# A change to a kernel

A Trainium2 kernel in raw Bass. Each change is traced through the code before it is run; then its result is given, and at the end why.

## The inputs

From the reference program:

~~~python
kernel_name = 'mk_sandwich_d1_jaxref_r8_d59c61'
~~~

The reference program's inputs, by name, type and shape:

~~~text
L0_attn_inputs: float32 [2, 1024, 128]
L0_attn_ln1_g: float32 [128]
L0_attn_ln1_b: float32 [128]
L0_attn_Wq: float32 [128, 16, 8]
L0_attn_Wk: float32 [128, 16, 8]
L0_attn_Wv: float32 [128, 16, 8]
L0_attn_Whq: float32 [16, 8, 32]
L0_attn_Whk: float32 [16, 8, 32]
L0_attn_Wo: float32 [16, 8, 128]
L0_attn_ln2_g: float32 [128]
L0_attn_ln2_b: float32 [128]
L0_attn_W1: float32 [128, 512]
L0_attn_b1: float32 [512]
L0_attn_W2: float32 [512, 128]
L0_attn_b2: float32 [128]
L0_ffn_ln1_w: float32 [4, 128]
L0_ffn_ln2_w: float32 [4, 128]
L0_ffn_wq: float32 [4, 128, 1024]
L0_ffn_wk: float32 [4, 128, 256]
L0_ffn_wv: float32 [4, 128, 256]
L0_ffn_wo: float32 [4, 1024, 128]
L0_ffn_wr: float32 [4, 128, 8]
L0_ffn_wg: float32 [4, 8, 128, 256]
L0_ffn_wu: float32 [4, 8, 128, 256]
L0_ffn_wd: float32 [4, 8, 256, 128]
~~~

## The kernel

This version passes the check below. Parts that the changes do not touch are left out, as marked.

~~~python
from contextlib import ExitStack
import numpy as np
import concourse.bass as bass
from concourse import mybir
F32 = mybir.dt.float32
F32R = mybir.dt.float32r
BF16 = mybir.dt.bfloat16
ALU = mybir.AluOpType
ACT = mybir.ActivationFunctionType
AX = mybir.AxisListType
P = 128
B, SEQ, D = 2, 1024, 128
TPB = SEQ // P
NT = B * TPB
H1, F1, NB, MLP = 16, 8, 32, 512
HG = 4
NG1 = H1 // HG
MCH = MLP // P
CLUSTER = 0.1
L, NH, NKV, HD, FF, E = 4, 16, 4, 64, 256, 8
GQ = NH // NKV
WE = 2 * FF + 2 * D
TRI = [t * (t + 1) // 2 for t in range(TPB + 1)]
NEG = -1.0e9
CH = 512
NCH = SEQ // CH
TPC = TPB // NCH
HEADS = NKV * B
ROW = [n // 2 % B for n in range(HEADS)]
GROUP = [n // 4 * 2 + n % 2 for n in range(HEADS)]
FIRST = [ROW.index(b) for b in range(B)]
LAST = [HEADS - 1 - ROW[::-1].index(b) for b in range(B)]
WG = GQ * HD + 2 * HD
def max_pieces(t):
    keys = (t + 1) * P
    return [(h, w, k0, min(k0 + CH, keys)) for k0 in range(0, keys, CH) for w in (max(1, CH // (keys - k0)),)
            for h in range(0, GQ, w)]
PIECES = [sum(len(max_pieces(i)) for i in range(t)) for t in range(TPB + 1)]
N_MAX2 = PIECES[TPB]
N_MAXED = N_MAX2 + 1
def chunk_maxima(n, c):
    return [("M", n, t, m) for t in range(c * TPC, (c + 1) * TPC) for m in range(len(max_pieces(t)))]
def projections(n, c):
    return [("P", n, c, u) for u in range(3)]
EARLY = projections(0, 0) + [("W", j) for j in range(TPB // 2)] + projections(0, 1) + chunk_maxima(0, 0) + [("J", 0, 0)] + chunk_maxima(0, 1) + [("J", 0, 1)]
MAIN = projections(1, 0) + projections(1, 1)
# ... lines 47 to 52 left out
N_PAIR = MAIN.index(("M", 1, 0, 0))
BANK = {item: 6 + i % 2 for i, item in enumerate(EARLY)}
# ... lines 55 to 59 left out
UNITS = B * E * 4
EXPERTS = L * B * E
GATES = 4
NORMS = 4 * L
def unit(n):
    return n // UNITS, n // (UNITS // B) % B, n // 4 % E, n // 2 % 2, n % 2
STEPS = [(t, kt) for t in range(TPB) for kt in range(t + 1)]
def planned(plan, priority, handover, late=0, narrow="", switch=0, slack=None, ring=None, pairs=0):
    ring, held, taken = ring or {}, [None] * pairs, {}
    missing = {key: len(set(after)) for key, (_, after) in plan.items()}
    users = {}
    for key, (_, after) in plan.items():
        for a in set(after):
            users.setdefault(a, []).append(key)
    end, free, ready, order = {}, {}, {}, {engine: [] for engine in ("tensor", "scalar", "vector", "gpsimd", "sync", "land")}
    def passed(a, engine):
        return 0 if a[0] == engine or "land" in (a[0], engine) else handover + late * (a[0] == "tensor")
    def arrive(key):
        ready[key] = max([0] + [end[a] + passed(a, key[0]) for a in plan[key][1]])
    def vacant():
        free_at = [(max([0] + [end[a] + handover for a in ring.get(holder, ())]), i) for i, holder in enumerate(held)
                   if all(a in end for a in ring.get(holder, ()))]
        return min(free_at) if free_at else (float("inf"), None)
    def start(key):
        if key[0] == "land":
            return ready[key]
        before = order["tensor"][-1][0] if order["tensor"] else "S"
        turn = key[0] == "tensor" and (key[1][0] in narrow) != (before in narrow)
        return max(ready[key], free.get(key[0], 0) + switch * turn, vacant()[0] if key in ring else 0)
    chain, left = {}, {key: len(users.get(key, ())) for key in plan}
    open_ends = [key for key in plan if not left[key]]
    while open_ends:
        key = open_ends.pop()
        chain[key] = plan[key][0] + max([0] + [passed(key, user[0]) + chain[user] for user in users.get(key, ())])
        for a in set(plan[key][1]):
            left[a] -= 1
            if not left[a]:
                open_ends.append(a)
    def choice():
        if slack is None:
            return min(ready, key=lambda key: (start(key), priority.index(key[1][0])))
        first, engine = min((start(key), key[0]) for key in ready)
        near = [key for key in ready if key[0] == engine and start(key) <= first + slack.get(engine, 0)]
        return max(near, key=lambda key: chain[key] + first - start(key))
    for key in plan:
        if not missing[key]:
            arrive(key)
    while ready:
        key = choice()
        began = start(key)
        if key in ring:
            i = vacant()[1]
            taken[key[1]], held[i] = (i, held[i] and held[i][1]), key
        end[key] = free[key[0]] = began + plan[key][0]
        del ready[key]
        order[key[0]].append(key[1])
        for user in users.get(key, ()):
            missing[user] -= 1
            if not missing[user]:
                arrive(user)
    assert len(end) == len(plan)
    return (order, taken) if pairs else order
ROOTS = [(0, 0), (1, 0), (0, 1), (1, 1), (2, 0), (3, 0), (4, 0), (2, 1), (3, 1), (4, 1)]
PASSES = NG1 * B
STACKS = 3
def fills(n):
    return n // 2 * 33 + n % 2 * 18
def rooted(k, b):
    return ROOTS.index((k, b))
def chunked(k, c):
    return 2 * rooted(k, c // 2) + c % 2
def scaled(k, c):
    return chunked(k, c) - 2 * sum(kk == 3 for kk, _ in ROOTS[:rooted(k, c // 2)])
def opening_order():
    plan, last, ring = {}, {}, {}
    def stage(engine, name, cost, *after):
        kind = engine, name[0]
        plan[engine, name] = (cost, [a for a in after if a] + ([last[kind]] if kind in last and engine != "land" else []))
        last[kind] = engine, name
    def banks(name, *readers):
        ring["tensor", name] = list(readers)
    def centre(k, c, *ready):
        stage("vector", ("Na", k, c), 830, *ready)
        stage("vector", ("Nb", k, c), 700, ("vector", ("Na", k, c)))
        stage("scalar", ("Ns", k, c), 620, ("vector", ("Nb", k, c)), ("tensor", ("H", PASSES - 1, 0)) if k == 2 else None)
        stage("vector", ("Nv", k, c), 690, ("scalar", ("Ns", k, c)))
    def root(k, b):
        stage("scalar", ("Nd", k, b), 1500 + 1300 * (k > 1), ("vector", ("Nv", k, 2 * b + 1)))
        stage("vector", ("Ni", k, b), 200, ("scalar", ("Nd", k, b)))
    def scale(k, c):
        stage("scalar", ("Nm", k, c), 1100, ("vector", ("Ni", k, c // 2)))
    def turn(k, c):
        stage("tensor", ("NT", k, c), 520, ("scalar", ("Nm", k, c)))
        banks(("NT", k, c), ("vector", ("NX", k, c)))
        stage("vector", ("NX", k, c), 690, ("tensor", ("NT", k, c)), ("tensor", ("T", PASSES - 1, 1)) if k == 2 else None)
    for b in range(B):
# ... lines 156 to 165 left out
        for c in chunks:
# ... lines 167 to 174 left out
            banks(("VT", c), ("scalar", ("VC", c)))
            stage("scalar", ("VC", c), 620, ("tensor", ("VT", c)))
            stage("sync", ("QD", c), 2600, ("vector", ("QL", c)))
            stage("land", ("QD", c), 2500, ("sync", ("QD", c)))
    for p in range(PASSES):
        g, b = divmod(p, B)
        for s in range(2):
            fill = ("land", ("TD", p, 0) if s else ("TD", p - 1, 1)) if s or p else None
            stage("tensor", ("H", p, s), 1800, ("scalar", ("QC", 2 * b + 1)), ("tensor", ("T", p - 1, s)) if p else None)
            banks(("H", p, s), ("vector", ("HS", p, s)))
            stage("vector", ("HM", p, s), 1230, ("tensor", ("H", p, s)))
            stage("vector", ("HS", p, s), 1230, ("vector", ("HM", p, s)))
            stage("scalar", ("HE", p, s), 1150, ("vector", ("HS", p, s)))
            stage("vector", ("HR", p, s), 1230, ("scalar", ("HE", p, s)))
            stage("vector", ("HI", p, s), 250, ("vector", ("HR", p, s)))
            stage("gpsimd", ("HN", p, s), 2700, ("vector", ("HI", p, s)))
            stage("tensor", ("T", p, s), 1050, ("gpsimd", ("HN", p, s)), fill)
            banks(("T", p, s), ("scalar", ("TH", p, s)), ("vector", ("TL", p, s)))
            stage("scalar", ("TH", p, s), 1150, ("tensor", ("T", p, s)))
            stage("vector", ("TL", p, s), 1250, ("scalar", ("TH", p, s)))
            free = ("tensor", ("S", p - STACKS, N_S1 - 1)) if p >= STACKS else None
            stored = ("land", ("QD", 3 if p else 1))
            stage("sync", ("TD", p, s), 7000, ("scalar", ("TH", p, s)), free, stored)
            stage("sync", ("TE", p, s), 2500, ("vector", ("TL", p, s)), ("sync", ("TD", p, s)))
            stage("land", ("TD", p, s), 3500, ("sync", ("TE", p, s)))
        for c in range(2):
            for t in range(4):
                for h in range(HG):
                    stage("tensor", ("M", p, c, t, h), 450, ("land", ("TD", p, 1)))
                    banks(("M", p, c, t, h), ("vector", ("M", p, c, t, h)))
                    stage("vector", ("M", p, c, t, h), 1220, ("tensor", ("M", p, c, t, h)),
                          ("tensor", ("J", p - 2, c)) if p > 1 else None)
            stage("tensor", ("J", p, c), 150, ("vector", ("M", p, c, 3, HG - 1)))
            banks(("J", p, c), ("scalar", ("J", p, c)))
            stage("scalar", ("J", p, c), 250, ("tensor", ("J", p, c)), ("land", ("JR", p - 2, c)) if p > 1 else None)
            stage("sync", ("JR", p, c), 600, ("scalar", ("J", p, c)))
            stage("land", ("JR", p, c), 1900, ("sync", ("JR", p, c)))
        stage("gpsimd", ("F", p), 900, ("tensor", ("V", p - 2, 2 * TPB - 1)) if p > 1 else None, ("scalar", ("VC", 2 * b + 1)),
              ("vector", ("Nv", 1, 3)))
        for j in range(2 * TPB):
            c, kt = divmod(j, TPB)
            for h in range(HG):
                n = j * HG + h
                before = p * N_S1 + n
                old = divmod(before - 3, N_S1)
                stage("tensor", ("S", p, n), 225, ("land", ("JR", p, c)), ("scalar", ("S", *old)) if before > 2 else None,
                      ("tensor", ("QT", 3)), ("tensor", ("VT", 3)))
                used = divmod(p * 2 * TPB + j - 2, 2 * TPB)
                stage("scalar", ("S", p, n), 603, ("tensor", ("S", p, n)), ("tensor", ("V", *used)) if p or j > 1 else None)
# ... lines 224 to 233 left out
    for b in range(B):
# ... lines 235 to 246 left out
        for c in chunks:
# ... lines 248 to 250 left out
            for i in range(2):
                stage("tensor", ("U", c, i), 1750, ("vector", ("NX", 2, c)), ("land", ("W2",)))
                banks(("U", c, i), ("scalar", ("Re", c, i)))
                stage("scalar", ("Re", c, i), 1260, ("tensor", ("U", c, i)), ("tensor", ("Dn", c - 2)) if c > 1 else None)
# ... lines 255 to 257 left out
            centre(3, c, ("vector", ("Dx", c)))
        root(3, b)
        for c in chunks:
            stage("vector", ("R", c), 1100, ("vector", ("Ni", 3, b)), ("land", ("XR", b)))
            centre(4, c, ("vector", ("R", c)))
        root(4, b)
        for c in chunks:
            scale(4, c)
    kinds = ["R", "Dx", "Dn", "Re", "U", "B2", "Ax", "Wo", "Ac", "A", "Ni", "Nd", "NX", "NT", "Nm", "Nv", "Ns", "Nb", "Na", "X", "QT",
             "QC", "QH", "QL", "QD", "VT", "VC", "W2", "XR", "JR", "J", "D", "C", "F", "HI", "HN", "HR", "HS", "HM", "HE", "H", "T", "TL", "TH", "TD", "TE",
             "M", "V", "S"]
    return planned(plan, kinds, 150, 150, ("V",), 110, {"vector": 120, "tensor": 200}, ring, 2)
N_S1 = 2 * TPB * HG
OPENING, PAIR = opening_order()
def network_order():
    plan, last = {}, {}
    def stage(engine, name, cost, *after):
        kind = engine, name[0]
        plan[engine, name] = (cost, [a for a in after if a] + ([last[kind]] if kind in last and engine != "land" else []))
        last[kind] = engine, name
    def ring(l, item):
        free = BEFORE[item]
        if free:
            return [reader(l, free)]
        q = 4 * l
        if BANK[item] >= 4:
            q, h = q + (BANK[item] < 6), BANK[item] % 2
            return [("scalar", ("Nh", q, h)), ("vector", ("Nl", q, h))]
        return [("vector", ("Hf", UNITS * l - 1))] if l else []
    def reader(l, item):
        return ("scalar" if item[0] in "JW" else "vector", (item[0], l, *item[1:]))
    def norm(q, b, ready, old, banks):
        for h in range(2):
            stage("scalar", ("Ns", q, h), 560, ready, ("tensor", ("T", q - 1, 1)) if q else None)
        stage("vector", ("Nv", q), 1400, ("scalar", ("Ns", q, 1)))
        stage("scalar", ("Nd", q), 1500, ("vector", ("Nv", q)))
        stage("vector", ("Ni", q), 260, ("scalar", ("Nd", q)))
        for h in range(2):
            stage("scalar", ("Nm", q, h), 1150, ("vector", ("Ni", q)))
        for h in range(2):
            stage("tensor", ("T", q, h), 500, ("scalar", ("Nm", q, h)), *banks[h])
            stage("scalar", ("Nh", q, h), 690, ("tensor", ("T", q, h)), *old)
            stage("vector", ("Nl", q, h), 740, ("scalar", ("Nh", q, h)))
    def experts_done(l, b):
        g = B * l + b
        for c in range(2):
            stage("scalar", ("Yc", g, c), 630, ("tensor", ("Y", (g * E + E - 1) * 4 + 2 * c + 1)), ("tensor", ("T", min(4 * l + 3 + b, NORMS - 1), 1)),
                  ("tensor", ("Yt", g - 1, c)) if g else None)
            stage("tensor", ("Yt", g, c), 500, ("scalar", ("Yc", g, c)))
            stage("vector", ("Yx", g, c), 700, ("tensor", ("Yt", g, c)))
        stage("vector", ("Nc", 4 * (l + 1) + b), 950, ("vector", ("Yx", g, 1)))
    def weights(l):
        stage("sync", ("Aw", l), 4500, ("vector", ("Nc", 4 * l - 1)) if l else None)
        stage("land", ("Aw", l), 2500, ("sync", ("Aw", l)))
        stage("scalar", ("Wa", l), 2200, ("land", ("Aw", l)), ("tensor", ("G", B * l - 1)) if l else None)
        stage("vector", ("Wb", l), 2600, ("scalar", ("Wa", l)))
# ... lines 314 to 357 left out
    def attended_step(l, g):
        def step(g):
            return (l, g // TRI[TPB], *STEPS[g % TRI[TPB]])
        _, n, t, kt = step(g)
        T = n * TPB + t
        def back(engine, what, k):
            return (engine, (what, *step(g - k))) if g >= k else None
        def tile(engine, what, k):
            return (engine, (what, l, *divmod(T - k, TPB))) if T >= k else None
# ... lines 367 to 384 left out
    def route(l, b):
        g, q = B * l + b, 4 * l + 2 + b
        stage("tensor", ("G", g), 3400, ("vector", ("Nl", q, 1)), *z_free(l, 5 * b + 2))
        stage("vector", ("Ga", g), 800, ("tensor", ("G", g)), ("gpsimd", ("A", l, HEADS - 1, NCH - 1, 2)))
        stage("scalar", ("Ge", g), 1500, ("vector", ("Ga", g)))
        stage("vector", ("Gb", g), 3600, ("scalar", ("Ge", g)), ("tensor", ("Gt", g - 1, 1)) if g else None)
        for h in range(2):
            stage("tensor", ("Gt", g, h), 500, ("vector", ("Gb", g)), *z_free(l, 5 * b + 3 + h))
            stage("scalar", ("Gc", g, h), 630, ("tensor", ("Gt", g, h)), ("land", ("Gd", g - 1)) if g else None)
        stage("sync", ("Gd", g), 600, ("scalar", ("Gc", g, 1)))
        stage("land", ("Gd", g), 3000, ("sync", ("Gd", g)))
    def z_free(l, z):
        if z < 2:
            return [("scalar", ("J", l, HEADS - 1, 1))]
        b, z = divmod(z - 2, 5)
        g, q = B * l + b, 4 * l + 2 + b
        return ([("scalar", ("Nh", q, z)), ("vector", ("Nl", q, z))] if z < 2 else [("vector", ("Ga", g))] if z == 2
                else [("scalar", ("Gc", g, z - 3))])
# ... lines 403 to 468 left out
NETWORK = network_order()
def ds(i, n=1):
    return bass.ds(i, n)
class Norm:
    def __init__(self, sem, name, kind, eps, src, out, turned=None):
        self.square = None
        self.kind, self.eps, self.src, self.out, self.turned = kind, eps, src, out, turned
        self.vec, self.act, self.ten = sem(name + "_vec"), sem(name + "_act"), sem(name + "_ten")
        self.centred = 6 if kind == "ln" else 0
        self.var_ready = self.centred + 5
        self.out_ready = self.centred + 10
        self.steps_vec = self.out_ready + (4 if turned else 0)
        self.steps_act = 5
        self.steps_ten = 4 if turned else 0
    def full(self, c):
        return self.out_ready + c + 1
def program(nc, x_in, ln1_g, ln1_b, Wq, Wk, Wv, Whq, Whk, Wo, ln2_g, ln2_b, W1, b1, W2, b2,
            f_ln1, f_ln2, wq, wk, wv, wo, wr, wg, wu, wd, cos_in, sin_in, out):
    with ExitStack() as ctx:
        def sem(name):
            return ctx.enter_context(nc.semaphore(name))
        def sb(name, shape, dt=F32, where=ctx):
            return where.enter_context(nc.sbuf_tensor(name, shape, dt))
        psA = ctx.enter_context(nc.psum_tensor("psA", [P, 8, 512], F32))
# ... lines 493 to 513 left out
        s_const = sem("constants_made")
# ... lines 515 to 529 left out
        thi = sb("thi", [P, SEQ], F32R, where=first)
# ... lines 531 to 536 left out
        kst = [sb(f"kst_{i}", [P, HG, SEQ], F32R, where=first) for i in range(STACKS)]
        qst = [sb("qst_0", [P, 2, HG, 512], F32R, where=first)]
        def under(name, shape, dt, *tiles):
            below = ExitStack()
            used = [sb(n, shp, d, where=below) for n, shp, d in tiles]
            below.close()
            return used, sb(name, shape, dt, where=first)
# ... lines 544 to 556 left out
        qkd = nc.dram_tensor("query_key_halves", (2, 2, P, NT * P), F32, kind="Internal").ap()
# ... lines 558 to 606 left out
        qs1_0, square2 = over("qs1_0", [P, NCH, GQ, CH], F32R, [("square2", [P, NT, D], F32)])
        qs1_1, eh1, el1, gate = over("qs1_1", [P, NCH, GQ, CH], F32R, [("eh1", [P, WE], F32R)], [("el1", [P, WE], F32R)], [("gate", [P, GATES, 512], F32)])
        qs1 = [qs1_0, qs1_1]
        eh = [sb("eh0", [P, WE], F32R, where=second), eh1, eh2]
# ... lines 611 to 616 left out
        routing = nc.dram_tensor("routing_weights", (L * B, E, SEQ), F32, kind="Internal").ap()
        halves = nc.dram_tensor("expert_weight_halves", (E, 2, P, WE), F32, kind="Internal").ap()
        kept = nc.dram_tensor("outer_kept", (P, NT * D), F32, kind="Internal").ap()
        n7.square = square2
        s_na, s_nb, s_sq, s_vr, s_sd, s_ri, s_sc = (sem("chunk_mean"), sem("chunk_centred"), sem("chunk_squared"), sem("chunk_square_sums"),
                                                    sem("deviation"), sem("deviation_inverted"), sem("chunk_scaled"))
        s_ntn, s_xt = sem("chunk_turned"), sem("chunk_with_gain")
        s_qt, s_qc, s_qh, s_ql = sem("qk_in_psum"), sem("qk_copied"), sem("qk_high"), sem("qk_low")
        s_qd = [sem(f"qk_halves_in_dram_{b}") for b in range(B)]
        s_vt, s_vc = sem("values1_in_psum"), sem("values1_copied")
        s_lg, s_hm, s_hs, s_he = sem("cluster_logits"), sem("cluster_max"), sem("cluster_max_off"), sem("cluster_exp")
        s_hr, s_hv, s_hn = sem("cluster_sums"), sem("cluster_sums_inverted"), sem("cluster_normed")
        s_tt, s_th, s_tl, s_td = sem("cluster_turned"), sem("cluster_high"), sem("cluster_low"), sem("stacks1_filled")
        s_v32c, s_v32 = sem("v32_constants"), sem("v32_filled")
        s_m1, s_mx1, s_j1, s_jc1 = sem("max1_scores"), sem("max1_taken"), sem("max1_turned"), sem("max1_copied")
        s_jr = [[sem(f"max1_in_stack_{i}_{c}") for c in range(2)] for i in range(2)]
        s_qk1, s_ex1, s_pv1 = sem("scores1"), sem("exp1"), sem("pv1")
        s_oc1, s_ot1, s_on1 = sem("out1_copied"), sem("out1_turned"), sem("out1_normed")
        s_w2 = sem("mlp_weights_loaded")
        s_a1t, s_a1c, s_wo1, s_wo1x = sem("attn1_turned"), sem("attn1_copied"), sem("wo1_in_psum"), sem("wo1_added")
        s_up1, s_re1, s_dn1, s_b2, s_dx1 = sem("up1_in_psum"), sem("relu1"), sem("down1_in_psum"), sem("bias1_added"), sem("down1_added")
        s_r1, s_r2 = sem("outer1_updated"), sem("outer2_updated")
# ... lines 639 to 663 left out
        N_ROUTE = 19
        PV_FREE = 2 * TPB + 2
        N_CS2 = 8 + E + 5
        N_ATTN = HEADS * TRI[TPB]
        def half(t, b):
            return t[:, b * TPB:(b + 1) * TPB, :]
        def split(w):
            return w // (B * E) * E + w % E + 1
        def held(w):
            return (w % E + 2) % 3 if w // E % B else w % 2
        def reloads(w):
            return sum(held(v) == held(w) and v // E % B for v in range(w + 1))
        def clips(q):
            return max(q - 1, 0)
        def tiles(t, c):
            return t[:, 4 * c:4 * c + 4, :]
        def columns(t, c):
            return t[:, c * CH:(c + 1) * CH]
        def norm_source(k):
            return outer if k in (0, 4) else inner
        def norm_scratch(k, c):
            if k == 2:
                return columns(qT, c).rearrange("p (t d) -> p t d", t=4)
            return tiles(outer if k == 1 else inner, c)
        def pair(*item):
            i = PAIR[item][0]
            return psA[:, 4 + 2 * i:6 + 2 * i, :].rearrange("p a n -> p (a n)")
# ... lines 691 to 695 left out
            def done(ins):
                nonlocal k
                k += 1
                ins.then_inc(n.vec, 1)
            def own():
                v.wait_ge(n.vec, base + k)
# ... lines 702 to 723 left out
        def norm_scalar(a, n, run=0, start=()):
            base, vbase = run * n.steps_act, run * n.steps_vec
            x = n.src
            for s, value in start:
                a.wait_ge(s, value)
            for c in range(4):
                if n.kind == "ln":
                    a.wait_ge(n.vec, vbase + n.centred - 3 + c)
                    x = normed
                nc.scalar.activation(n.square[:, 4 * c:4 * c + 4, :], x[:, 4 * c:4 * c + 4, :], ACT.Square).then_inc(n.act, 1)
            a.wait_ge(n.vec, vbase + n.var_ready)
            nc.scalar.activation(std[:, :], veps[:, :], ACT.Sqrt).then_inc(n.act, 1)
        def z_bank(z):
            return 4 + z % 2
        def expert_bank(b, c):
            return (6 if b == 0 else 4) + c
        def turned_bank(q, h):
            return banks[z_bank(5 * (q % 2) + h) if q // 2 % 2 else expert_bank(q % 2, h)]
        block = ctx.enter_context(nc.Block())
        @block.sync
        def _(sp):
            def load_x(c):
                return sp.dma_start(tiles(outer, c), x_in[c // 2, c % 2 * CH:(c % 2 + 1) * CH, :].rearrange("(t p) d -> p t d", p=P))
# ... lines 747 to 752 left out
            for c in (2, 3):
                load_x(c).then_inc(s_x[c], 16)
            sp.wait_ge(s_const, 1)
            for i, w in enumerate((Whq, Whk)):
                for h in range(H1):
                    sp.dma_start(bd[h * F1:(h + 1) * F1, i, h * NB:(h + 1) * NB], w[h]).then_inc(s_w1, 16)
            def put(s, r, row, h, src):
                if s:
                    sp.dma_start(kst[r][row:row + NB, h, :].bitcast(F32), src.bitcast(F32)).then_inc(s_td, 16)
                else:
                    sp.dma_start(qst[r][row:row + NB, :, h, :].bitcast(F32), src.bitcast(F32).rearrange("f (c n) -> f c n", c=2)).then_inc(s_td, 16)
            for what, *i in OPENING["sync"]:
                if what == "QD":
                    c = i[0]
                    sp.wait_ge(s_qh, 2 * c + 2)
                    sp.wait_ge(s_ql, 2 * c + 2)
                    for s in range(2):
                        for k, t in enumerate((qkh, qkl)):
                            sp.dma_start(columns(qkd[s, k], c), columns(t[:, s, :], c).bitcast(F32)).then_inc(s_qd[c // 2], 16)
                elif what == "TD":
                    p, s = i
                    (g, b), r = divmod(p, B), p % STACKS
                    if p >= STACKS:
                        sp.wait_ge(s_qk1, (p - STACKS + 1) * N_S1)
                    else:
                        sp.wait_ge(s_qd[0], 128)
                        if p:
                            sp.wait_ge(s_qd[1], 128)
                    sp.wait_ge(s_th, 2 * p + s + 1)
                    for h in range(HG):
                        for row in ((0, 64) if s else (0, 32)):
                            put(s, r, row, h, thi[h * NB:(h + 1) * NB, :])
                    for j, k in enumerate((0, 1, 0) if s else (0, 0, 1)):
                        row = 96 + j * F1
                        src = qkd[s, k, g * HG * F1:(g + 1) * HG * F1, b * SEQ:(b + 1) * SEQ].rearrange("(h f) n -> f h n", h=HG)
                        if s:
                            sp.dma_start(kst[r][row:row + F1, :, :].bitcast(F32), src).then_inc(s_td, 16)
                        else:
                            for c in range(2):
                                sp.dma_start(qst[r][row:row + F1, c, :, :].bitcast(F32), src[:, :, c * CH:(c + 1) * CH]).then_inc(s_td, 16)
                elif what == "TE":
                    p, s = i
                    r = p % STACKS
                    sp.wait_ge(s_tl, 2 * p + s + 1)
                    for h in range(HG):
                        put(s, r, 32 if s else 64, h, tlo[h * NB:(h + 1) * NB, :])
                    if p == 0 and s == 1:
                        for l in range(L):
                            sp.dma_start(fcol[:, l:l + 1], f_ln1[l].rearrange("(d a) -> d a", a=1)).then_inc(s_w2, 16)
# ... lines 802 to 805 left out
                        sp.dma_start(b2r[:, :], b2.rearrange("(a d) -> a d", a=1).broadcast_to([P, D])).then_inc(s_w2, 16)
                elif what == "JR":
                    p, c = i
                    sp.wait_ge(s_jc1, 2 * p + c + 1)
                    sp.dma_start(qst[p % STACKS][120:121, c, :, :].bitcast(F32).rearrange("a h (t n) -> a (h t) n", t=4),
                                 mrow[p % 2][c][:, :].bitcast(F32)).then_inc(s_jr[p % 2][c], 16)
                elif what == "W2":
                    sp.wait_ge(s_lg, 2 * PASSES)
                    sp.dma_start(w_up, W1).then_inc(s_w2, 16)
                    sp.dma_start(w_dn, W2.rearrange("(c p) d -> p c d", p=P)).then_inc(s_w2, 16)
                elif what == "XR":
                    b = i[0]
# ... lines 818 to 825 left out
            for what, *i in NETWORK["sync"]:
# ... lines 827 to 872 left out
                elif what == "B":
# ... lines 874 to 876 left out
                    if k > 2:
                        sp.wait_ge(s_hw, 2 * (k - 2))
                    sp.dma_start(spread[:, k % 3, :], routing[B * l + b, e:e + 1, c * CH:(c + 1) * CH].broadcast_to([P, CH])).then_inc(s_wb[k % 3], 16)
                else:
                    l, n, c, *part = i
# ... lines 882 to 912 left out
        N_GAIN = 16 * (4 + 3)
        N_W1 = 16 * 2 * H1
        N_W2 = 16 * (2 * L + 2 + MCH + 2)
        N_AW = 16 * 9
        @block.gpsimd
        def _(g_):
            g = nc.gpsimd
            g_.sem_inc(s_su, 4)
            g.memset(bd[:, :, :], 0.0).then_inc(s_const, 1)
            g.memset(ident[:, :], 0.0).then_inc(s_cs1, 1)
            g_.wait_ge(s_cs1, 1)
            g.affine_select(out=ident[:, :], in_=ident[:, :], compare_op=ALU.not_equal, fill=1.0, base=0,
                            pattern=[[-1, P]], channel_multiplier=1).then_inc(s_const, 1)
            for k in range(2):
                g.memset(eps[:, k:k + 1], (1e-5, 1e-6)[k]).then_inc(s_const, 1)
            for r in range(STACKS):
                g_.wait_ge(s_const, 4 + r)
                g.memset(kst[r][96:P, :, :].bitcast(F32), 1.0).then_inc(s_const, 1)
            g_.wait_ge(s_const, 4 + STACKS)
            for what, *i in OPENING["gpsimd"]:
                if what == "HN":
                    p, s = i
                    g_.wait_ge(s_hv, 2 * p + s + 1)
                    f = feat[:, s, :].rearrange("p (x n) -> p x n", n=NB)
                    g.tensor_tensor(f, f, smr[:, s, :].unsqueeze(2).broadcast_to([P, TPB * HG, NB]), ALU.mult).then_inc(s_hn, 1)
                elif what == "F":
                    p = i[0]
                    g, b = nc.gpsimd, p % B
                    if p == 0:
                        g_.wait_ge(s_vr, chunked(1, 3) + 1)
                        g.memset(outer[:, :, :], 0.0).then_inc(s_v32c, 1)
                        g_.wait_ge(s_v32c, 1)
                        g.memset(v32[:, :, :, :, F1:F1 + 1], 1.0).then_inc(s_v32c, 1)
                        g_.wait_ge(s_v32c, 2)
                    if p > 1:
# ... lines 948 to 1015 left out
        def _(a):
            act = nc.scalar.activation
            a.sem_inc(s_ex, 4)
            for what, *i in OPENING["scalar"]:
# ... lines 1020 to 1025 left out
                elif what == "Nd":
                    k, b = i
                    j, hs = int(k in (1, 2)), slice(b * TPB, (b + 1) * TPB)
                    if (k, b) == (0, 0):
                        a.wait_ge(s_const, 4)
                    a.wait_ge(s_vr, 2 * rooted(k, b) + 2)
                    act(std[:, hs], vsum[:, hs], ACT.Sqrt, bias=eps[:, j:j + 1], scale=1.0 / D).then_inc(s_sd, 1)
# ... lines 1033 to 1039 left out
                elif what == "QC":
                    c = i[0]
                    a.wait_ge(s_qt, c + 1)
                    for s, t in enumerate((qT, kT)):
                        act(columns(t, c), columns(pair("QT", c), s), ACT.Copy).then_inc(s_qc, 1)
                elif what == "QH":
                    c = i[0]
                    a.wait_ge(s_qt, c + 1)
                    for s in range(2):
                        act(columns(qkh[:, s, :], c), columns(pair("QT", c), s), ACT.Copy, scale=1.0 if s else float(F1) ** -0.5).then_inc(s_qh, 1)
                elif what == "VC":
                    c = i[0]
                    a.wait_ge(s_vt, c + 1)
                    act(tiles(vtok, c).rearrange("p t n -> p (t n)"), columns(pair("VT", c), 0), ACT.Copy).then_inc(s_vc, 1)
                elif what == "HE":
                    p, s = i
                    a.wait_ge(s_hs, 2 * p + s + 1)
                    act(feat[:, s, :], feat[:, s, :], ACT.Exp).then_inc(s_he, 1)
                elif what == "TH":
                    p, s = i
                    a.wait_ge(s_tt, 2 * p + s + 1)
                    if p or s:
                        a.wait_ge(s_td, 16 * fills(2 * p + s))
                    act(thi[:, :], pair("T", p, s), ACT.Copy, scale=1.0 if s else CLUSTER).then_inc(s_th, 1)
                elif what == "J":
                    p, c = i
                    a.wait_ge(s_j1, 2 * p + c + 1)
                    if p > 1:
                        a.wait_ge(s_jr[p % 2][c], 16 * (p // 2))
                    act(mrow[p % 2][c][:, :], pair("J", p, c)[0:4 * HG, 0:P], ACT.Copy, scale=-1.0).then_inc(s_jc1, 1)
                elif what == "S":
                    p, n = i
                    j, h = divmod(n, HG)
                    n += p * N_S1
                    step = p * 2 * TPB + j
                    if n == 0:
                        a.wait_ge(s_qt, 4)
                        a.wait_ge(s_vt, 4)
                    a.wait_ge(s_qk1, n + 1)
                    if h == 0 and step > 1:
                        a.wait_ge(s_pv1, step - 1)
# ... lines 1081 to 1087 left out
                elif what == "Re":
# ... lines 1089 to 1092 left out
                    if c == 0 and i == 0:
                        a.wait_ge(s_qk1, (PASSES - 2) * N_S1)
                        a.wait_ge(s_w2, N_W2)
                    for m in range(2 * i, 2 * i + 2):
# ... lines 1097 to 1101 left out
            for what, *i in NETWORK["scalar"]:
# ... lines 1103 to 1182 left out
                elif what == "Gc":
                    g, h = i
                    a.wait_ge(s_ct, 2 * g + h + 1)
                    if g:
                        a.wait_ge(s_gd, 16 * g)
                    act(wrow[:, h * CH:(h + 1) * CH], banks[z_bank(5 * (g % B) + 3 + h)][0:E, :], ACT.Copy).then_inc(s_cth, 1)
                elif what == "Eh":
                    w = i[0]
# ... lines 1191 to 1207 left out
                elif what == "Yc":
# ... lines 1209 to 1211 left out
                    if g:
                        a.wait_ge(s_yt, 2 * (g - 1) + c + 1)
                    act(nbc[:, c * CH:(c + 1) * CH], banks[expert_bank(g % B, c)], ACT.Copy).then_inc(s_yc, 1)
            norm_scalar(a, n7, 0)
        @block.tensor
        def _(t_):
# ... lines 1218 to 1220 left out
            def read(item):
                before = PAIR[item][1]
                if before is None:
                    return
                what, *i = before
                if what == "NT":
                    t_.wait_ge(s_xt, 4 * (i[0] == 2) + i[1] + 1)
                elif what == "QT":
                    t_.wait_ge(s_qc, 2 * i[0] + 2)
                    t_.wait_ge(s_qh, 2 * i[0] + 2)
                    t_.wait_ge(s_ql, 2 * i[0] + 2)
                elif what == "VT":
                    t_.wait_ge(s_vc, i[0] + 1)
                elif what == "H":
                    t_.wait_ge(s_hs, 2 * i[0] + i[1] + 1)
                elif what == "T":
                    t_.wait_ge(s_th, 2 * i[0] + i[1] + 1)
                    t_.wait_ge(s_tl, 2 * i[0] + i[1] + 1)
                elif what == "M":
                    p, c, t, h = i
                    t_.wait_ge(s_mx1, ((2 * p + c) * 4 + t) * HG + h + 1)
                elif what == "J":
                    t_.wait_ge(s_jc1, 2 * i[0] + i[1] + 1)
                elif what == "C":
                    t_.wait_ge(s_on1, 2 * (2 * i[0] + i[1] + 1))
                elif what == "A":
                    t_.wait_ge(s_a1c, i[0] + 1)
                elif what == "Wo":
                    t_.wait_ge(s_wo1x, i[0] + 1)
                elif what == "U":
                    t_.wait_ge(s_re1, 2 * i[0] + i[1] + 1)
                else:
                    t_.wait_ge(s_dx1, i[0] + 1)
            def turn4(dst, src, first_tile):
                for i in range(4):
                    ins = nc.tensor.transpose(dst[:, i * P:(i + 1) * P], src[:, first_tile + i, :], ident[:, :])
                return ins
            t_.wait_ge(s_const, 2)
            for what, *i in OPENING["tensor"]:
                if what == "NT":
# ... lines 1261 to 1280 left out
                elif what == "H":
# ... lines 1282 to 1287 left out
                    for t in range(TPB):
                        T = b * TPB + t
# ... lines 1290 to 1292 left out
                elif what == "T":
                    p, s = i
                    t_.wait_ge(s_hn, 2 * p + s + 1)
                    read(("T", p, s))
                    for t in range(TPB):
                        ins = nc.tensor.transpose(pair("T", p, s)[:, t * P:(t + 1) * P], feat[:, s, t * P:(t + 1) * P], ident[:, :])
                    ins.then_inc(s_tt, 1)
                elif what == "M":
                    p, c, t, h = i
                    r = p % STACKS
                    if (c, t, h) == (0, 0, 0):
                        t_.wait_ge(s_td, 16 * fills(2 * p + 2))
                    read(("M", p, c, t, h))
                    for k in range(2):
                        ins = mm(columns(pair("M", p, c, t, h), k), qst[r][0:120, c, h, t * P:(t + 1) * P], kst[r][0:120, h, k * CH:(k + 1) * CH],
                                 start=True, stop=True)
                    ins.then_inc(s_m1, 1)
                elif what == "J":
                    p, c = i
                    t_.wait_ge(s_mx1, (2 * p + c + 1) * 4 * HG)
                    read(("J", p, c))
                    nc.tensor.transpose(pair("J", p, c)[0:4 * HG, 0:P], mxp1[:, p % 2, c, :], ident[:, :]).then_inc(s_j1, 1)
                elif what == "S":
                    p, n = i
                    j, h = divmod(n, HG)
                    c, kt = divmod(j, TPB)
                    r, k = p % STACKS, p * N_S1 + n
                    if kt == 0 and h == 0:
                        t_.wait_ge(s_jr[p % 2][c], 16 * (p // 2 + 1))
                        if p == 0:
                            t_.wait_ge(s_const, 4 + STACKS)
                    if k > 2:
                        t_.wait_ge(s_ex1, k - 2)
                    mm(psS1[:, k % 3, :], kst[r][0:121, h, kt * P:(kt + 1) * P], qst[r][0:121, c, h, :], start=True, stop=True).then_inc(s_qk1, 1)
                elif what == "V":
                    p, j = i
# ... lines 1329 to 1343 left out
                        ins = nc.tensor.transpose(pair("C", p, c)[:, k * P:(k + 1) * P], osb[:, c, k * P:(k + 1) * P], ident[:, :])
# ... lines 1345 to 1418 left out
            def project(l, n, c, w):
                g, b = GROUP[n], ROW[n]
                xs = slice(b * SEQ + c * CH, b * SEQ + (c + 1) * CH)
                ws = slice(w * P, (w + 1) * P)
                t_.wait_ge(s_wsl, 3 * l + 3)
                t_.wait_ge(s_nl, 2 * (4 * l + b) + c + 1)
                vacant(l, ("P", n, c, w))
                dst = banks[BANK["P", n, c, w]]
                mm(dst, wah[:, g, ws], xh[:, xs], start=True, stop=False)
                mm(dst, wal[:, g, ws], xh[:, xs], start=False, stop=False)
                mm(dst, wah[:, g, ws], xl[:, xs], start=False, stop=True).then_inc(s_pj, 1)
            def project_values(l, j):
                t_.wait_ge(s_wsl, 3 * l + 3)
                t_.wait_ge(s_nl, 2 * (4 * l + j // 4) + 2)
                vacant(l, ("W", j))
                for k in range(2):
                    ts = slice((2 * j + k) * P, (2 * j + k + 1) * P)
                    dst = banks[BANK["W", j]][:, k * NKV * HD:(k + 1) * NKV * HD]
                    mm(dst, xh[:, ts], wvh[:, :], start=True, stop=False)
                    mm(dst, xh[:, ts], wvl[:, :], start=False, stop=False)
                    ins = mm(dst, xl[:, ts], wvh[:, :], start=False, stop=True)
                ins.then_inc(s_vp, 1)
# ... lines 1441 to 1459 left out
            def turn_maximum(l, n, c):
                t_.wait_ge(s_mr, (l * HEADS + n) * N_MAXED + (PIECES[TPC], N_MAXED)[c])
                vacant(l, ("J", n, c))
                nc.tensor.transpose(banks[BANK["J", n, c]][0:GQ * TPC, 0:P], mxq[:, c, :], ident[:, :]).then_inc(s_jt, 1)
# ... lines 1464 to 1507 left out
            def out_projection(l, n, t):
                t_.wait_ge(s_at, (l * HEADS + n) * TPB + t + 2)
                for i in range(2):
                    ins = mm(psO[t % 2][:, 0:D], att[:, t % 2, i * P:(i + 1) * P],
                             wos[:, GROUP[n], i, :], start=(i == 0), stop=(i == 1))
                ins.then_inc(s_wo, 1)
            def expand(dst, w, w0, cs):
                mm(dst, eh[held(w)][:, w0:w0 + P], xh[:, cs], start=True, stop=False)
                mm(dst, eh[held(w)][:, w0:w0 + P], xl[:, cs], start=False, stop=False)
                return mm(dst, el[held(w)][:, w0:w0 + P], xh[:, cs], start=False, stop=True)
# ... lines 1518 to 1532 left out
            def up2(n):
                l, b, e, c, f = unit(n)
                if n % UNITS > 1:
                    t_.wait_ge(s_hf, n - 1)
                cs = slice(b * SEQ + c * CH, b * SEQ + (c + 1) * CH)
                expand(banks[(2 * n + 1) % 4], n // 4, FF + f * P, cs).then_inc(s_gu, 1)
# ... lines 1539 to 1614 left out
        def _(v):
# ... lines 1616 to 1618 left out
            for what, *i in OPENING["vector"]:
# ... lines 1620 to 1649 left out
                elif what == "NX":
                    k, c = i
                    j = 2 * (k == 2)
                    if k == 2:
                        v.wait_ge(s_tt, 2 * PASSES)
                    elif c == 0:
                        v.wait_ge(s_gain, N_GAIN)
# ... lines 1657 to 1666 left out
                elif what == "HM":
                    p, s = i
                    v.wait_ge(s_lg, 2 * p + s + 1)
                    vec.tensor_reduce(smm[:, s, :], pair("H", p, s).rearrange("p (x n) -> p x n", n=NB), AX.X, ALU.max).then_inc(s_hm, 1)
                elif what == "HS":
                    p, s = i
                    if p:
                        v.wait_ge(s_tt, 2 * (p - 1) + s + 1)
                    v.wait_ge(s_hm, 2 * p + s + 1)
                    vec.tensor_tensor(feat[:, s, :].rearrange("p (x n) -> p x n", n=NB), pair("H", p, s).rearrange("p (x n) -> p x n", n=NB),
                                      smm[:, s, :].unsqueeze(2).broadcast_to([P, TPB * HG, NB]), ALU.subtract).then_inc(s_hs, 1)
                elif what == "HR":
                    p, s = i
                    v.wait_ge(s_he, 2 * p + s + 1)
                    vec.tensor_reduce(sms[:, s, :], feat[:, s, :].rearrange("p (x n) -> p x n", n=NB), AX.X, ALU.add).then_inc(s_hr, 1)
                elif what == "HI":
                    p, s = i
                    v.wait_ge(s_hr, 2 * p + s + 1)
                    if p:
                        v.wait_ge(s_hn, 2 * (p - 1) + s + 1)
                    vec.reciprocal(smr[:, s, :], sms[:, s, :]).then_inc(s_hv, 1)
                elif what == "TL":
                    p, s = i
                    if p or s:
                        v.wait_ge(s_td, 16 * fills(2 * p + s))
                    v.wait_ge(s_th, 2 * p + s + 1)
                    if s:
                        vec.tensor_tensor(tlo[:, :], pair("T", p, s), thi[:, :], ALU.subtract).then_inc(s_tl, 1)
                    else:
                        vec.scalar_tensor_tensor(out=tlo[:, :], in0=pair("T", p, s), scalar=CLUSTER, in1=thi[:, :],
                                                 op0=ALU.mult, op1=ALU.subtract).then_inc(s_tl, 1)
                elif what == "M":
                    p, c, t, h = i
                    n = ((2 * p + c) * 4 + t) * HG + h
# ... lines 1701 to 1703 left out
                    vec.tensor_reduce(mxp1[:, p % 2, c, h * 4 + t:h * 4 + t + 1], pair("M", p, c, t, h), AX.X, ALU.max).then_inc(s_mx1, 1)
                elif what == "D":
# ... lines 1706 to 1712 left out
                    tok = columns(pair("C", p, c), 0).rearrange("p (t h f) -> p t h f", t=4, h=HG)
                    vec.reciprocal(rd1[:, :, :], tok[:, :, :, F1]).then_inc(s_on1, 1)
                    v.wait_ge(s_on1, 2 * n + 1)
                    vec.tensor_tensor(tiles(attn1, 2 * b + c)[:, :, g * HG * F1:(g + 1) * HG * F1].rearrange("p t (h f) -> p t h f", h=HG),
                                      tok[:, :, :, 0:F1], rd1[:, :, :].unsqueeze(3).broadcast_to([P, 4, HG, F1]), ALU.mult).then_inc(s_on1, 1)
                elif what == "Ac":
                    c = i[0]
# ... lines 1720 to 1744 left out
            def normalise(it, t):
                v.wait_ge(s_dn, it * TPB + t + 3)
                if t == 0:
                    v.wait_ge(s_pv, it * TRI[TPB] + 5)
                v.wait_ge(s_at, it * TPB + t + 1)
                vec.reciprocal(rden[:, :], psO[t % 2][:, 256:512]).then_inc(s_rd, 1)
                v.wait_ge(s_rd, it * TPB + t + 1)
                vec.tensor_tensor(att[:, t % 2, :], psO[t % 2][:, 0:256], rden[:, :], ALU.mult).then_inc(s_at, 1)
            def rope(l, n, c, w):
                u, cs = (l * HEADS + n) * NCH + c, slice(c * CH, (c + 1) * CH)
                v.wait_ge(s_pj, 3 * u + w + 1)
                if u:
                    if w < 2:
                        v.wait_ge(s_lo, 2 * (u - 1) + w + 1)
                    else:
                        v.wait_ge(s_kl, u)
                bank = banks[BANK["P", n, c, w]]
                vec.tensor_tensor(rb[:, w, :], bank, sinT[:, cs], ALU.mult).then_inc(s_rp, 1)
                vec.tensor_tensor(ra[:, w, :], bank, cosT[:, cs], ALU.mult).then_inc(s_rp, 1)
            def maximum(l, n, t, m):
                it, c, (h, w, k0, k1) = l * HEADS + n, t // TPC, max_pieces(t)[m]
                if m == 0 and t % TPC == 0:
                    if it:
                        v.wait_ge(s_jt, (it - 1) * NCH + c + 1)
                    if c:
                        v.wait_ge(s_mr, it * N_MAXED + PIECES[TPC])
                v.wait_ge(s_ms, it * N_MAX2 + PIECES[t] + m + 1)
                dst = (mxp[:, k0 // CH, :] if c else mxq[:, 0, :]).rearrange("p (h t) -> p h t", t=TPC)[:, h:h + w, t % TPC]
                bank = banks[BANK["M", n, t, m]][:, 0:w * (k1 - k0)].rearrange("p (h n) -> p h n", h=w)
                vec.tensor_reduce(dst, bank, AX.X, ALU.max).then_inc(s_mr, 1)
# ... lines 1775 to 1777 left out
                def each(x):
                    return r1[:, x, :].unsqueeze(2).broadcast_to([P, TPB, E])
# ... lines 1780 to 1910 left out
_INS = ["L0_attn_inputs", "L0_attn_ln1_g", "L0_attn_ln1_b", "L0_attn_Wq", "L0_attn_Wk", "L0_attn_Wv", "L0_attn_Whq",
# ... lines 1912 to 1914 left out
def rope_tables():
    inv = (1.0 / np.float32(10000.0) ** (np.arange(0, HD, 2, dtype=np.float32) / np.float32(HD))).astype(np.float32)
    f = np.arange(SEQ, dtype=np.float32)[:, None] * inv
    c, s = np.cos(f).astype(np.float32), np.sin(f).astype(np.float32)
    return np.concatenate([c, c], 1), np.concatenate([-s, s], 1)
def kernel(**inputs):
# ... lines 1921 to 1925 left out
    for name, a in [(n, inputs[n]) for n in _INS] + [("rope_cos", cos), ("rope_sin", sin)]:
        a = np.ascontiguousarray(a)
        arrays[f"in_{name}"] = a
        args.append(nc.dram_tensor(f"in_{name}", a.shape, mybir.dt.from_np(a.dtype), kind="ExternalInput").ap())
    args.append(nc.dram_tensor("out_0", (B, SEQ, D), F32, kind="ExternalOutput").ap())
# ... lines 1931 to 1934 left out
~~~

## The check

Each version is built for the chip and then run in the instruction-level simulator with its race detector on. The run must end, and the outputs must be finite and agree with the reference within bounds. A version can fail by a data race, a semaphore race, a deadlock, NaN or inf, wrong values, a read of memory that it has not written, or a refusal by the build. The simulator fills memory that was never written with NaN and refuses most reads of bytes that still belong to an earlier tile. The race detector takes semaphore waits and drains, with what follows from them, as order. Queue order serves between TensorE's matmuls and transposes, except in the row-tile case below; on another engine it does not order a compute instruction's write after an earlier compute instruction's read, whatever the distance. It also counts as data races, when nothing orders them, two engines on one PSUM bank and 32-partition quadrant, reads included; two matmuls from different row tiles of one tiling mode into one bank and quadrant; and two Pool instructions in which different Q7 cores both read or both write the same 16 partitions, the cores being counted from each operand's start partition. A wait on an engine's compute instruction covers its earlier compute instructions. Most reads of SBUF or PSUM bytes last written under another tensor's name are refused, padding included.

## Change 1, to the kernel above

~~~diff
--- before.py
+++ after.py
@@ -122,8 +122,7 @@
 ROOTS = [(0, 0), (1, 0), (0, 1), (1, 1), (2, 0), (3, 0), (4, 0), (2, 1), (3, 1), (4, 1)]
 PASSES = NG1 * B
 STACKS = 3
-def fills(n):
-    return n // 2 * 33 + n % 2 * 18
+FILLS = 12
 def rooted(k, b):
     return ROOTS.index((k, b))
 def chunked(k, c):
@@ -194,13 +193,14 @@
             stage("vector", ("TL", p, s), 1250, ("scalar", ("TH", p, s)))
             free = ("tensor", ("S", p - STACKS, N_S1 - 1)) if p >= STACKS else None
             stored = ("land", ("QD", 3 if p else 1))
-            stage("sync", ("TD", p, s), 7000, ("scalar", ("TH", p, s)), free, stored)
+            stage("sync", ("TQ", p, s), 3700 - 1800 * s, free, stored)
+            stage("sync", ("TD", p, s), 5000, ("scalar", ("TH", p, s)), free)
             stage("sync", ("TE", p, s), 2500, ("vector", ("TL", p, s)), ("sync", ("TD", p, s)))
-            stage("land", ("TD", p, s), 3500, ("sync", ("TE", p, s)))
+            stage("land", ("TD", p, s), 3500, ("sync", ("TE", p, s)), ("sync", ("TQ", p, s)))
         for c in range(2):
             for t in range(4):
                 for h in range(HG):
-                    stage("tensor", ("M", p, c, t, h), 450, ("land", ("TD", p, 1)))
+                    stage("tensor", ("M", p, c, t, h), 450, ("land", ("TD", p, 1)), ("tensor", ("J", p, 0)) if c and t + h > 1 else None)
                     banks(("M", p, c, t, h), ("vector", ("M", p, c, t, h)))
                     stage("vector", ("M", p, c, t, h), 1220, ("tensor", ("M", p, c, t, h)),
                           ("tensor", ("J", p - 2, c)) if p > 1 else None)
@@ -264,7 +264,7 @@
         for c in chunks:
             scale(4, c)
     kinds = ["R", "Dx", "Dn", "Re", "U", "B2", "Ax", "Wo", "Ac", "A", "Ni", "Nd", "NX", "NT", "Nm", "Nv", "Ns", "Nb", "Na", "X", "QT",
-             "QC", "QH", "QL", "QD", "VT", "VC", "W2", "XR", "JR", "J", "D", "C", "F", "HI", "HN", "HR", "HS", "HM", "HE", "H", "T", "TL", "TH", "TD", "TE",
+             "QC", "QH", "QL", "QD", "VT", "VC", "W2", "XR", "JR", "J", "D", "C", "F", "HI", "HN", "HR", "HS", "HM", "HE", "H", "T", "TL", "TH", "TD", "TE", "TQ",
              "M", "V", "S"]
     return planned(plan, kinds, 150, 150, ("V",), 110, {"vector": 120, "tensor": 200}, ring, 2)
 N_S1 = 2 * TPB * HG
@@ -626,7 +626,8 @@
         s_vt, s_vc = sem("values1_in_psum"), sem("values1_copied")
         s_lg, s_hm, s_hs, s_he = sem("cluster_logits"), sem("cluster_max"), sem("cluster_max_off"), sem("cluster_exp")
         s_hr, s_hv, s_hn = sem("cluster_sums"), sem("cluster_sums_inverted"), sem("cluster_normed")
-        s_tt, s_th, s_tl, s_td = sem("cluster_turned"), sem("cluster_high"), sem("cluster_low"), sem("stacks1_filled")
+        s_tt, s_th, s_tl, s_td = sem("cluster_turned"), sem("cluster_high"), sem("cluster_low"), sem("clusters_in_stacks")
+        s_tq = [sem(f"qk_in_stack_{r}") for r in range(STACKS)]
         s_v32c, s_v32 = sem("v32_constants"), sem("v32_filled")
         s_m1, s_mx1, s_j1, s_jc1 = sem("max1_scores"), sem("max1_taken"), sem("max1_turned"), sem("max1_copied")
         s_jr = [[sem(f"max1_in_stack_{i}_{c}") for c in range(2)] for i in range(2)]
@@ -771,25 +772,34 @@
                             sp.dma_start(columns(qkd[s, k], c), columns(t[:, s, :], c).bitcast(F32)).then_inc(s_qd[c // 2], 16)
                 elif what == "TD":
                     p, s = i
+                    r = p % STACKS
+                    if p >= STACKS:
+                        sp.wait_ge(s_qk1, (p - STACKS + 1) * N_S1)
+                    elif p:
+                        sp.wait_ge(s_qd[0], 128)
+                        sp.wait_ge(s_qd[1], 128)
+                    sp.wait_ge(s_th, 2 * p + s + 1)
+                    for h in range(HG):
+                        for row in ((0, 64) if s else (0, 32)):
+                            put(s, r, row, h, thi[h * NB:(h + 1) * NB, :])
+                elif what == "TQ":
+                    p, s = i
                     (g, b), r = divmod(p, B), p % STACKS
                     if p >= STACKS:
                         sp.wait_ge(s_qk1, (p - STACKS + 1) * N_S1)
                     else:
+                        sp.wait_ge(s_const, 4 + STACKS)
                         sp.wait_ge(s_qd[0], 128)
                         if p:
                             sp.wait_ge(s_qd[1], 128)
-                    sp.wait_ge(s_th, 2 * p + s + 1)
-                    for h in range(HG):
-                        for row in ((0, 64) if s else (0, 32)):
-                            put(s, r, row, h, thi[h * NB:(h + 1) * NB, :])
                     for j, k in enumerate((0, 1, 0) if s else (0, 0, 1)):
                         row = 96 + j * F1
                         src = qkd[s, k, g * HG * F1:(g + 1) * HG * F1, b * SEQ:(b + 1) * SEQ].rearrange("(h f) n -> f h n", h=HG)
                         if s:
-                            sp.dma_start(kst[r][row:row + F1, :, :].bitcast(F32), src).then_inc(s_td, 16)
+                            sp.dma_start(kst[r][row:row + F1, :, :].bitcast(F32), src).then_inc(s_tq[r], 16)
                         else:
                             for c in range(2):
-                                sp.dma_start(qst[r][row:row + F1, c, :, :].bitcast(F32), src[:, :, c * CH:(c + 1) * CH]).then_inc(s_td, 16)
+                                sp.dma_start(qst[r][row:row + F1, c, :, :].bitcast(F32), src[:, :, c * CH:(c + 1) * CH]).then_inc(s_tq[r], 16)
                 elif what == "TE":
                     p, s = i
                     r = p % STACKS
@@ -1059,7 +1069,7 @@
                     p, s = i
                     a.wait_ge(s_tt, 2 * p + s + 1)
                     if p or s:
-                        a.wait_ge(s_td, 16 * fills(2 * p + s))
+                        a.wait_ge(s_td, 16 * FILLS * (2 * p + s))
                     act(thi[:, :], pair("T", p, s), ACT.Copy, scale=1.0 if s else CLUSTER).then_inc(s_th, 1)
                 elif what == "J":
                     p, c = i
@@ -1301,7 +1311,8 @@
                     p, c, t, h = i
                     r = p % STACKS
                     if (c, t, h) == (0, 0, 0):
-                        t_.wait_ge(s_td, 16 * fills(2 * p + 2))
+                        t_.wait_ge(s_td, 32 * FILLS * (p + 1))
+                        t_.wait_ge(s_tq[r], 16 * 9 * (p // STACKS + 1))
                     read(("M", p, c, t, h))
                     for k in range(2):
                         ins = mm(columns(pair("M", p, c, t, h), k), qst[r][0:120, c, h, t * P:(t + 1) * P], kst[r][0:120, h, k * CH:(k + 1) * CH],
@@ -1688,7 +1699,7 @@
                 elif what == "TL":
                     p, s = i
                     if p or s:
-                        v.wait_ge(s_td, 16 * fills(2 * p + s))
+                        v.wait_ge(s_td, 16 * FILLS * (2 * p + s))
                     v.wait_ge(s_th, 2 * p + s + 1)
                     if s:
                         vec.tensor_tensor(tlo[:, :], pair("T", p, s), thi[:, :], ALU.subtract).then_inc(s_tl, 1)
~~~

### Trace

**Step 1. The hunks.**
1. `fills(n)` is replaced by `FILLS = 12`.
2. Plan: the sync stage `TD` is split into `TQ` (after `free, stored`) and `TD` (after `TH`, `free`). `land TD` now also follows `TQ`. Tensor `M` with `c` and `t + h > 1` gains an edge on `("J", p, 0)`.
3. `kinds` gains `"TQ"`.
4. `s_td` is renamed, and three semaphores `s_tq[r]` are added.
5. Sync code: `TD` keeps the `thi` puts into `qst`/`kst` rows 0 to 95. `TQ` takes the `qkd` loads into rows 96 to 119, counted on `s_tq[r]`, with a new wait on `s_const`.
6. `TH`, `M` and `TL` wait on new counts, and `M` also waits on `s_tq[r]`.

**Step 2. Does 12 match the increments on `s_td`?** In `TD`, `for h in range(HG)` times two rows gives 8 puts. `TE` adds 4 puts. That is 12 per (p, s) for either s. The old 18 and 15 were these 12 plus 6 or 3 `qkd` loads, and those loads have moved.
- `TH(0,1)` waits 192, `TH(1,0)` waits 384, and the last, `TH(7,1)`, waits 192·15 = 2880.
- `M(0)` waits 32·12·1 = 384, and `M(7)` waits 3072 = 192·16.

All of these equal every put made before that point.

**Step 3. Can other increments meet an `s_td` wait?** `TD(p,s)` issues only after `sp.wait_ge(s_th, 2 * p + s + 1)`. `TH(p,s)` has itself waited for 192·(2p+s), so no put of (p,s) is counted before all earlier ones have landed. `TE(p,s)` waits for `s_tl`, behind `TL`. At `M(p)`, the next group `TD(p+1,0)` needs `TH(p+1,0)`, which waited for exactly 384(p+1). The counts are full multiples of 16 per DMA, which the Trainium skill's DMA page requires before data counts as landed. These waits also keep `thi` and `tlo` from being rewritten under a DMA's read.

**Step 4. `s_tq[r]`.** For s = 0 there are three rows times two chunks, 6 DMAs; for s = 1 there are 3. The sum is 9, or 144. `M` waits `16 * 9 * (p // STACKS + 1)`: p = 0 gives 144 on r = 0, p = 4 gives 288 on r = 1, p = 7 gives 432 on r = 1 (passes 1, 4, 7).

Could `TQ(3)` raise `s_tq[0]` before `M(0)` has waited? `TQ(3)` waits `s_qk1 >= 1 * N_S1`, the last `S` of pass 0. That `S` stands behind `M(0)` on the tensor queue, through J, JR and `s_jr`. The increments are therefore ordered after the wait.

**Step 5. `TQ` now runs ahead of `TH`. What did the old `s_th` wait cover?** It implied `HN`, hence gpsimd past its `kst[r][96:P]` memsets. Those bytes are what `TQ` with s = 1 overwrites. The new code has `sp.wait_ge(s_const, 4 + STACKS)`, which is 7. The increments are bd 1, ident 1, eps 2 and kst 3, total 7. So memset comes before the load for p = 0, 1, 2, and later passes follow on the same sync program. The memsets need nothing from `OPENING["sync"]`, so the early wait cannot block itself.

**Step 6. Source data.** `TQ(0)` reads batch 0 of `qkd` after `s_qd[0] >= 128`: two chunks times 4 DMAs times 16 is 128. `TQ(1)` reads batch 1 after both. `TQ(2)` waits for both as well. From p = 3 the sync engine has already passed both waits.

**Step 7. Reuse of the stacks.** Only `qst_0` is printed as a plain tile; the others' allocation is left out, along with what lies beneath them. The sizes fit `qkh`/`qkl`: 4096 fp32 per partition each. Their last readers are the `QD` DMAs, which `s_qd` closes; `TQ` and `TD` both wait for it when p is 1 or 2. `TD(0)` no longer waits on `s_qd`, but `qst_0` and `kst_0` hold no other printed tensor before that.

For p ≥ 3 both parts wait for the last `S(p-3)`. That completion covers the earlier `M` and `S` reads on the tensor queue. `TE` follows `TD` on sync, so it inherits those waits. Rows written are 0-95 (`TD`, `TE`), 96-119 (`TQ`) and 120 (`JR`, or the memset for `kst`). They are disjoint, and all are filled before `M` reads 0:120 and `S` reads 0:121.

**Step 8. Deadlock on the in-order sync queue.** Each runtime wait needs its producer planned earlier. `TQ` has `free` and `stored`; `QD` is chained, so `QD(3)` brings `QD(0..2)`. `M`'s wait on `s_tq` is planned through `land TD`, which follows `TQ(p,1)`, chained after `TQ(p,0)`.

`TD(1,0)` lacks a direct edge: it waits `s_qd[1] >= 128`, and its plan entry dropped `stored`. Could it be queued before `QD(3)`? `TD(1,0)` needs `H(1,0)`, which needs `QC(3)`. From there come H 1800, HM, HS and HR at 1230 each, HE 1150, HI 250, HN 2700, T 1050, TH 1150: about 11.8 µs plus handovers. `QD(3)` needs only `QL(3)`.

Can `QL(3)` starve on vector? `QL` belongs to the readers that `read` requires before QT's pair is reused (`s_ql`), and only two pairs exist. Its ring entry is among lines left out, but if the plan mirrors that wait, delaying `QL(3)` holds one pair and forces vector gaps in which `QL` starts first. `T(1,0)` also waits for `land TD(0,1)`, so sync has about 3500 + 1050 + 1150 ns after `TE(0,1)` in which a ready `QD(3)` goes first. The inversion looks very unlikely, though no explicit edge rules it out. `TD(1,1)` is covered: `T(1,1)` follows `land TD(1,0)`, hence `TQ(1,0)` and `QD(3)`.

**Step 9. The new `M` edge.** `J(p,0)` needs vector `M(p,0,3,3)`, and no `M(p,1,...)` precedes that in its chain, so there is no cycle. `M(p,1,0,0)` and `M(p,1,0,1)` may occupy both pairs before J. Their vector readers need only `J(p-2,1)`. `J(p-1,0)` is chained after `J(p-2,1)`, and the new edge puts `J(p-1,0)` before the rest of pass p-1's M. So they drain, and J gets a pair. Bank reuse at runtime still goes through `read(...)` with `PAIR`'s predecessor.

**Step 10. Names and build.** `TQ` is dispatched by its own `elif`, and `planned` builds its sync order. Visible uses of `fills` are all replaced; hidden lines cannot be checked. Three semaphores are added; the total cannot be formed, but growth is small. The DMAs themselves have unchanged shapes, and `qst`/`kst` are bitcast as earlier.

**Step 11. Weighing.** No certain fault was found. The riskiest new access is the early `TQ` write into `kst[r][96:]`, closed by `sp.wait_ge(s_const, 4 + STACKS)`, and into `qst[1]`/`qst[2]`, closed by the two `s_qd` waits. What remains is the missing plan edge for `TD(1,0)`, which would show as a deadlock, and unseen tiles beneath the stacks. The forecast is that the version passes.

Verdict before the run: it passes the check (chance of passing: 86 in 100).

### Result

The version passed the check. It also gave the right result on a Trainium2 chip.

## Why change 1 passed

A near version failed with a semaphore race:

~~~text
SemaphoreRace: DVE (I-37477) waits for semaphore $141 stacks1_filled >= 288, which can be met by SP (I-110) (incremented it to 16), SP (I-111) (incremented it to 32), SP (I-112) (incremented it to 48), SP (I-113) (incremented it to 64), SP (I-114) (incremented it to 80), SP (I-115) (incremented it to 96), SP (I-118) (incremented it to 112), SP (I-119) (incremented it to 128), SP (I-120) (incremented it to 144), SP (I-122) (incremented it to 160), SP (I-123) (incremented it to 176), SP (I-124) (incremented it to 192), SP (I-125) (incremented it to 208), SP (I-126) (incremented it to 224), SP (I-127) (incremented it to 240), SP (I-128) (incremented it to 256), SP (I-129) (incremented it to 272 [cut]
~~~

From that version to this one:

~~~diff
--- before.py
+++ after.py
@@ -123,6 +123,5 @@
 PASSES = NG1 * B
 STACKS = 3
-def fills(n):
-    return n // 2 * 33 + n % 2 * 18
+FILLS = 12
 def rooted(k, b):
     return ROOTS.index((k, b))
@@ -628,5 +627,6 @@
         s_lg, s_hm, s_hs, s_he = sem("cluster_logits"), sem("cluster_max"), sem("cluster_max_off"), sem("cluster_exp")
         s_hr, s_hv, s_hn = sem("cluster_sums"), sem("cluster_sums_inverted"), sem("cluster_normed")
-        s_tt, s_th, s_tl, s_td = sem("cluster_turned"), sem("cluster_high"), sem("cluster_low"), sem("stacks1_filled")
+        s_tt, s_th, s_tl, s_td = sem("cluster_turned"), sem("cluster_high"), sem("cluster_low"), sem("clusters_in_stacks")
+        s_tq = [sem(f"qk_in_stack_{r}") for r in range(STACKS)]
         s_v32c, s_v32 = sem("v32_constants"), sem("v32_filled")
         s_m1, s_mx1, s_j1, s_jc1 = sem("max1_scores"), sem("max1_taken"), sem("max1_turned"), sem("max1_copied")
@@ -797,8 +797,8 @@
                         src = qkd[s, k, g * HG * F1:(g + 1) * HG * F1, b * SEQ:(b + 1) * SEQ].rearrange("(h f) n -> f h n", h=HG)
                         if s:
-                            sp.dma_start(kst[r][row:row + F1, :, :].bitcast(F32), src).then_inc(s_td, 16)
+                            sp.dma_start(kst[r][row:row + F1, :, :].bitcast(F32), src).then_inc(s_tq[r], 16)
                         else:
                             for c in range(2):
-                                sp.dma_start(qst[r][row:row + F1, c, :, :].bitcast(F32), src[:, :, c * CH:(c + 1) * CH]).then_inc(s_td, 16)
+                                sp.dma_start(qst[r][row:row + F1, c, :, :].bitcast(F32), src[:, :, c * CH:(c + 1) * CH]).then_inc(s_tq[r], 16)
                 elif what == "TE":
                     p, s = i
@@ -1070,5 +1070,5 @@
                     a.wait_ge(s_tt, 2 * p + s + 1)
                     if p or s:
-                        a.wait_ge(s_td, 16 * fills(2 * p + s))
+                        a.wait_ge(s_td, 16 * FILLS * (2 * p + s))
                     act(thi[:, :], pair("T", p, s), ACT.Copy, scale=1.0 if s else CLUSTER).then_inc(s_th, 1)
                 elif what == "J":
@@ -1312,5 +1312,6 @@
                     r = p % STACKS
                     if (c, t, h) == (0, 0, 0):
-                        t_.wait_ge(s_td, 16 * fills(2 * p + 2))
+                        t_.wait_ge(s_td, 32 * FILLS * (p + 1))
+                        t_.wait_ge(s_tq[r], 16 * 9 * (p // STACKS + 1))
                     read(("M", p, c, t, h))
                     for k in range(2):
@@ -1699,5 +1700,5 @@
                     p, s = i
                     if p or s:
-                        v.wait_ge(s_td, 16 * fills(2 * p + s))
+                        v.wait_ge(s_td, 16 * FILLS * (2 * p + s))
                     v.wait_ge(s_th, 2 * p + s + 1)
                     if s:
~~~

The riskiest point was counting on `s_td` once the `qkd` loads no longer wait for `s_th`. The near version kept `.then_inc(s_td, 16)` on them. Its message has DVE waiting for `stacks1_filled >= 288`, which is `16 * fills(1)`, so likely `TL` of (0,1). The instruction ids suggest six `TQ(0,0)` loads, three `TQ(0,1)` loads, then `TD(0,0)` puts; that assignment is likely, since the message names only SP. Nine loads make 144, and nine of the twelve (0,0) puts then reach 288, with three puts unaccounted for. A wait that different increments can meet is the race, as the message's "which can be met by" reports.

Here the loads count on `s_tq[r]`, and `s_td` gets only 8 + 4 puts per (p, s). `TH` waits `16 * FILLS * (2 * p + s)` before it raises `s_th`. `TD` waits for that `s_th`, and `TE` for `s_tl`. So (p, s) adds nothing until every earlier put is counted.

On `s_tq[r]` the nine DMAs of one pass make 144. `TQ` of pass p + 3 waits on `s_qk1` for the last `S` of pass p, which stands behind pass p's `M` wait. The Trainium skill's DMA page states the same danger for DMAs in flight that share a semaphore.

The trace in hindsight. The forecast was right. Steps 3 and 4 decided it: gated `s_td` increments, and one nine-DMA group at a time on each `s_tq[r]`.

False: step 7, "Only `qst_0` is printed as a plain tile": the three `kst` tiles are printed plainly too. Step 8, "`QD(3)` needs only `QL(3)`": `stage` also chains it to the previous `QD`. Step 9, "need only `J(p-2,1)`": each also needs its tensor `M` and the previous vector `M`.

Step 7 on what lies beneath the stacks and step 8 on `QL` rested on left-out lines. The passing run settles both doubts for this build: no deadlock from the missing `TD(1,0)` edge, no conflict beneath the stacks. The chip result was right as well.

To carry over. When some DMAs of a shared semaphore are freed to issue earlier, check that each exact count can still be met by one set of increments alone; otherwise give the freed DMAs their own semaphores, one per slot that is gated before reuse.
